# A change to a kernel

A Trainium2 kernel in raw Bass. Each change is traced through the code before it is run; then its result is given, and at the end why.

## The inputs

From the reference program:

~~~python
kernel_name = 'mk_metaformer_d1_conv_nchw256_r4_eb007f'
~~~

The reference program's inputs, by name, type and shape:

~~~text
x: float32 [2, 64, 16, 16]
L0_conv_w_qk: float32 [128, 64]
L0_conv_g_qk: float32 [128]
L0_conv_b_qk: float32 [128]
L0_conv_m_qk: float32 [128]
L0_conv_v_qk: float32 [128]
L0_conv_w_v: float32 [64, 64]
L0_conv_g_v: float32 [64]
L0_conv_b_v: float32 [64]
L0_conv_m_v: float32 [64]
L0_conv_v_v: float32 [64]
L0_conv_w_p: float32 [64, 64]
L0_conv_g_p: float32 [64]
L0_conv_b_p: float32 [64]
L0_conv_m_p: float32 [64]
L0_conv_v_p: float32 [64]
L0_ffn_Wr: float32 [64, 8]
L0_ffn_br: float32 [8]
L0_ffn_ln_g: float32 [8, 64]
L0_ffn_ln_b: float32 [8, 64]
L0_ffn_W1: float32 [8, 64, 256]
L0_ffn_b1: float32 [8, 256]
L0_ffn_W2: float32 [8, 256, 64]
L0_ffn_b2: float32 [8, 64]
~~~

## The kernel

This version passes the check below. Parts that the changes do not touch are left out, as marked.

~~~python
from contextlib import ExitStack
import numpy as np
import concourse.bass as bass
from concourse import mybir
F32 = mybir.dt.float32
F32R = mybir.dt.float32r
BF16 = mybir.dt.bfloat16
U32 = mybir.dt.uint32
ALU = mybir.AluOpType
ACT = mybir.ActivationFunctionType
AX = mybir.AxisListType
P = 128
B, C, N = 2, 64, 256
HEADS, HD = 8, 8
AREAS = 4
T = N // AREAS
HALVES = 2
NH = N // HALVES
AH = AREAS // HALVES
HP = HEADS // 2
E, HID = 8, 256
CH = E * HID // P
CE = HID // P
EP = E // 2
# ... lines 25 to 28 left out
MEAN_D = IDENT + P
HMASK = MEAN_D + 1
IOTA = HMASK + HEADS
QSCALE = IOTA + E
FOLD = QSCALE + 8
BMASK = FOLD + C
NCONST = BMASK + B
# ... lines 36 to 47 stand in the diff
def bias_col(p, k, i):
    return (p * CE + k) * 2 + i
def metaformer(nc, x_split, x_double, consts, params, wqkv, wproj, w1, w2, out):
    ctx = ExitStack()
    with ctx:
        def sb(name, shape, dt=F32):
            return ctx.enter_context(nc.sbuf_tensor(name, shape, dt))
        def sem(name):
            return ctx.enter_context(nc.semaphore(name))
        xs = sb("xs", [P, N + P + B])
        xd = sb("xd", [P, B, N])
# ... lines 59 to 65 stand in the diff
        w2s = sb("w2s", [P, CH, C])
        warm = sb("warm", [P, P], BF16)
        neghalf = sb("neghalf", [P, 4])
        xc = sb("xc", [P, N])
        sq = sb("sq", [P, N])
        vare = sb("vare", [P, HALVES, B])
        rstd = sb("rstd", [P, HALVES, B])
        xn = sb("xn", [P, N])
        ks = sb("ks", [P, N])
        qs = sb("qs", [P, N])
        kr = sb("kr", [P, N])
# ... lines 77 to 83 stand in the diff
        bnst0 = sb("bnst0", [P, 8])
        bnms = sb("bnms", [P, 4])
        bnst = sb("bnst", [P, 8])
        ptot = sb("ptot", [P, 1])
        cpt = sb("cpt", [P, 1])
        rowmax = sb("rowmax", [P, 2, HEADS])
        sdif = sb("sdif", [P, 2, HEADS, T])
        prob = sb("prob", [P, 2, HEADS * T])
        rsum = sb("rsum", [P, AREAS, HEADS])
        rz = sb("rz", [P, AREAS, HEADS])
# ... lines 94 to 97 left out
        xc2 = sb("xc2", [P, HALVES, B, NH])
        sq2 = sb("sq2", [P, HALVES, B, NH])
        var2 = sb("var2", [P, HALVES, 2, B])
        rstd2 = sb("rstd2", [P, HALVES, 2, B])
        xn2 = sb("xn2", [P, HALVES, B * NH])
        lgs = sb("lgs", [P, HALVES, B, E])
        lg = sb("lg", [P, HALVES, B, E])
        top = sb("top", [P, HALVES, B, 8])
        topi = sb("topi", [P, HALVES, B, 8], U32)
        dif = sb("dif", [P, HALVES, B])
# ... lines 108 to 120 stand in the diff
        XC = [bank[7], bank[6]]
        VARB = [bank[5], bank[4]]
        RB = [bank[3], bank[2]]
        QP = [bank[0], bank[4]]
# ... lines 125 to 163 stand in the diff
            sp.dma_start(xs[:, :], x_split).then_inc(l_xs, 16)
            sp.dma_start(par[:, :], params).then_inc(l_par, 16)
            sp.dma_start(wq[:, :, :], wqkv).then_inc(l_wq, 16)
            sp.dma_start(cst[:, :], consts).then_inc(l_cst, 16)
            sp.dma_start(wp[:, :], wproj).then_inc(l_wp, 16)
            sp.dma_start(w1s[:, :], w1).then_inc(l_w1, 16)
# ... lines 170 to 175 stand in the diff
        @block.gpsimd
        def _(pool):
# ... lines 178 to 184 stand in the diff
                pool.wait_ge(v_bn, 1)
                pool.tensor_tensor(bnr[:, :], bnv[:, :], neghalf[:, :], ALU.pow)\
                    .then_inc(g_bnr, 1)
            def norm1(f):
# ... lines 189 to 209 stand in the diff
                                   neghalf[:, 0:B], ALU.pow).then_inc(g_rstd2, 1)
            def k_masked(a):
                pool.wait_ge(l_cst, 16)
                pool.wait_ge(a_kaff, 1)
                pool.tensor_tensor(
# ... lines 215 to 247 stand in the diff
                act.wait_ge(g_warm, 1)
                act.activation(tiny[:, :], warm[:, 0:1], ACT.Exp)
            def squares1(f):
                act.wait_ge(p_xc, f + 1)
# ... lines 252 to 254 left out
            def k_out(f):
                act.wait_ge(p_k, f + 1)
                act.wait_ge(v_bn, 5)
                act.activation(ks[:, f * NH:(f + 1) * NH], KP[f][:, 0:NH], ACT.Copy, scale=bnst[:, 1:2])\
                    .then_inc(a_ks, 1)
            def q_out(f):
                act.wait_ge(p_q, f + 1)
                act.wait_ge(v_bn, 5)
                act.activation(qs[:, f * NH:(f + 1) * NH], QP[f][:, 0:NH], ACT.Copy, scale=bnst[:, 0:1])\
                    .then_inc(a_qs, 1)
            def k_shifted():
# ... lines 266 to 283 stand in the diff
                        a = AH * f + i
                        act.activation(vblk[rows, HP * a:HP * (a + 1), cols],
                                       VP[f][i * T:(i + 1) * T, 0:P].rearrange("p (a c) -> p a c", c=32)[:, :, cols],
                                       ACT.Copy).then_inc(a_v, 1)
            def exp(a):
                act.wait_ge(v_sub, a + 1)
                if a >= 2:
                    act.wait_ge(p_t, a - 1)
# ... lines 292 to 294 left out
            def turned(a):
                act.wait_ge(p_t, a + 1)
                if a >= 2:
                    act.wait_ge(p_o, a - 1)
                act.activation(probT[:, a % 2].rearrange("p h i -> p (h i)"), PT[a % 2][:, :],
                               ACT.Copy).then_inc(a_pt, 1)
            def inverse_sums(f):
                act.wait_ge(p_rz, f + 1)
                act.wait_ge(p_o, AH * (f + 1))
                act.activation(rzs[:, f, :], OT[f][:, AH * P:2 * AH * P], ACT.Copy,
                               scale=bnst[:, 2:3]).then_inc(a_rzs, 1)
# ... lines 306 to 312 stand in the diff
                    act.activation(wps[:, b].rearrange("p k o -> p (k o)"), MISC[:, 0:2 * P], ACT.Copy,
                                   scale=cst[:, BMASK + b:BMASK + b + 1]).then_inc(a_wps, 1)
            def squares2(f):
                act.wait_ge(p_xc2, f + 1)
                act.wait_ge(v_ptot, 2)
                act.activation(sq2[:, f].rearrange("p b n -> p (b n)"), XC2[f][:, 0:B * NH],
                               ACT.Square, bias=cpt[:, 0:1]).then_inc(a_sq2, 1)
            def tanh(f):
                act.wait_ge(v_top, 5 * f + 5)
# ... lines 322 to 337 stand in the diff
                               bias=cpt[:, 0:1]).then_inc(xc2_ready, 1)
            def gelu_table():
                act.activation(tiny[:, :], warm[:, 0:1], ACT.Gelu)
            exp_table()
            squares1(0)
# ... lines 343 to 349 stand in the diff
            v_blocks(0)
# ... lines 351 to 357 stand in the diff
            turned(1)
            inverse_sums(0)
            exp(2)
            squares2(0)
            centred2(0)
            turned(2)
            exp(3)
            turned(3)
# ... lines 366 to 377 stand in the diff
            gelu(1, 2)
            gelu(1, 3)
        @block.vector
        def _(dve):
            def bn_variance():
                dve.wait_ge(l_par, 16)
                dve.tensor_scalar(bnv[:, :], par[:, VAR:VAR + 4], EPS_BN, None, ALU.add).then_inc(v_bn, 1)
            def bn_scale():
                dve.wait_ge(g_bnr, 1)
# ... lines 387 to 401 left out
            def centred1(f):
                dve.wait_ge(p_xc, f + 1)
                if f == 0:
                    dve.wait_ge(a_sq, 1)
                dve.tensor_copy(xc[:, f * NH:(f + 1) * NH], XC[f][:, 0:NH]).then_inc(v_xc, 1)
            def variance1(f):
                dve.wait_ge(p_var, f + 1)
                dve.tensor_scalar(vare[:, f, :], VARB[f][:, 0:B], EPS_C, None, ALU.add)\
                    .then_inc(v_vare, 1)
            def normed1(f):
                dve.wait_ge(p_rb, f + 1)
                dve.wait_ge(v_xc, 2)
                dve.tensor_tensor(xn[:, f * NH:(f + 1) * NH], xc[:, f * NH:(f + 1) * NH],
                                  RB[f][:, 0:NH], ALU.mult).then_inc(v_xn, 1)
            def k_scaled(f):
                dve.wait_ge(a_ks, f + 1)
                dve.wait_ge(p_rb, f + 1)
                dve.tensor_tensor(kr[:, f * NH:(f + 1) * NH], ks[:, f * NH:(f + 1) * NH], RB[f][:, 0:NH],
                                  ALU.mult).then_inc(v_kr, 1)
            def q_scaled(f):
                dve.wait_ge(a_qs, f + 1)
                dve.wait_ge(p_rb, f + 1)
                dve.tensor_tensor(qr[:, f * NH:(f + 1) * NH], qs[:, f * NH:(f + 1) * NH], RB[f][:, 0:NH],
                                  ALU.mult).then_inc(v_qr, 1)
            def k_masked(a):
                dve.wait_ge(v_kr, a // AH + 1)
                dve.scalar_tensor_tensor(
                    out=kmask[:, a], in0=kr[:, None, a * T:(a + 1) * T].broadcast_to((P, HEADS, T)),
                    scalar=bnst[:, 5:6], in1=cst[:, HMASK:HMASK + HEADS, None].broadcast_to((P, HEADS, T)),
                    op0=ALU.add, op1=ALU.mult).then_inc(v_kmask, 1)
# ... lines 432 to 435 left out
            def score_sub(a):
# ... lines 437 to 439 left out
                dve.tensor_tensor(sdif[:, a % 2], S[a % 2][:, :].rearrange("p (h j) -> p h j", h=HEADS),
                                  rowmax[:, a % 2, :, None].broadcast_to((P, HEADS, T)),
                                  ALU.subtract).then_inc(v_sub, 1)
            def prob_sum(a):
                dve.wait_ge(a_p, a + 1)
                dve.tensor_reduce(rsum[:, a, :], prob[:, a % 2, :].rearrange("p (h j) -> p h j", h=HEADS),
                                  AX.X, ALU.add).then_inc(v_sum, 1)
            def prob_inverse(f):
                areas = slice(AH * f, AH * (f + 1))
                dve.wait_ge(v_sum, AH * (f + 1))
                dve.reciprocal(rz[:, areas, :], rsum[:, areas, :]).then_inc(v_rz, 1)
            def prob_spread(f):
                areas = slice(AH * f, AH * (f + 1))
                dve.wait_ge(v_rz, f + 1)
                dve.tensor_copy(rzw[:, areas].rearrange("p a h r -> p (a h) r"),
                                rz[:, areas, :].rearrange("p a h -> p (a h)")[:, :, None]
                                .broadcast_to((P, AH * HEADS, P // HEADS))).then_inc(rzw_ready, 1)
            def normalise(f):
                dve.wait_ge(p_o, AH * (f + 1))
                dve.wait_ge(a_rzs, f + 1)
                dve.tensor_tensor(on[:, f].rearrange("p a b i -> p (a b i)"), OT[f][:, 0:AH * P],
                                  rzs[:, f, :], ALU.mult).then_inc(v_on, 1)
            def variance2(f):
                dve.wait_ge(p_var2, f + 1)
                dve.tensor_scalar(var2[:, f, 0, :], ROUT[f][:, AT[f]:AT[f] + B], 1.0 + EPS_T, EPS_T * EPS_T,
                                  ALU.mult, ALU.add).then_inc(v_var2, 1)
                dve.tensor_scalar(var2[:, f, 1, :], ROUT[f][:, AT[f]:AT[f] + B], EPS_T, None, ALU.add)\
                    .then_inc(v_var2, 1)
            def normed2(f):
                dve.wait_ge(p_rb2, f + 1)
                dve.wait_ge(xc2_ready, f + 1)
                dve.tensor_tensor(xn2[:, f, :], xc2[:, f].rearrange("p b n -> p (b n)"),
                                  XC2[f][:, 0:B * NH], ALU.mult).then_inc(v_xn2, 1)
            def router1(f):
                dve.wait_ge(p_lg, f + 1)
                dve.wait_ge(g_rstd2, 2 * f + 2)
                dve.tensor_tensor(lgs[:, f], ROUT[f][:, AT[f] + 64:AT[f] + 64 + B * E]
                                  .rearrange("p (b e) -> p b e", b=B),
                                  rstd2[:, f, 1, :, None].broadcast_to((P, B, E)), ALU.mult)\
                    .then_inc(v_lg, 1)
            def router2(f):
                dve.wait_ge(v_lg, 2 * f + 1)
                dve.tensor_tensor(lg[:, f], lgs[:, f], par[:, None, BR:BR + E].broadcast_to((P, B, E)),
                                  ALU.add).then_inc(v_lg, 1)
            def router3(f):
                dve.wait_ge(v_lg, 2 * f + 2)
                for b in range(B):
                    dve.max(top[:, f, b, :], lg[:, f, b, :]).then_inc(v_top, 1)
            def router4(f):
                dve.wait_ge(v_top, 5 * f + 2)
                for b in range(B):
                    dve.max_index(topi[:, f, b, :], top[:, f, b, :], lg[:, f, b, :]).then_inc(v_top, 1)
                dve.tensor_tensor(dif[:, f, :], top[:, f, :, 0], top[:, f, :, 1], ALU.subtract)\
                    .then_inc(v_top, 1)
            def router5(f):
                dve.wait_ge(v_top, 5 * f + 5)
                for i in range(2):
# ... lines 497 to 541 stand in the diff
                    .then_inc(v_ptot, 1)
                dve.tensor_copy(cpt[:, :], MISC[:, 386:387]).then_inc(v_ptot, 1)
            bn_variance()
            centred1(1)
# ... lines 546 to 568 left out
            prob_spread(0)
            score_max(2)
            score_sub(2)
            normalise(0)
# ... lines 573 to 582 stand in the diff
            router2(0)
# ... lines 584 to 629 stand in the diff
                pe.wait_ge(g_warm, 1)
                for _ in range(WARM):
                    fill(bank[0])
            def fill_later():
# ... lines 634 to 637 left out
            def centre1(f):
                pe.wait_ge(l_xs, 16)
                pe.matmul(XC[f][:, 0:NH], xs[:, CENTER:CENTER + P], xs[:, f * NH:(f + 1) * NH],
                          start=True, stop=True).then_inc(p_xc, 1)
            def var1_rows(f):
                pe.wait_ge(a_sq, f + 1)
                pe.matmul(VARB[f][:, 0:B], sq[:, f * NH:(f + 1) * NH], xs[:, MEAN_B:MEAN_B + B],
                          start=True, stop=True).then_inc(p_var, 1)
            def spread1(f):
                pe.wait_ge(l_cst, 16)
                pe.wait_ge(g_rstd, f + 1)
                for b in range(B):
                    mm = pe.matmul(RB[f][b * C:(b + 1) * C, 0:NH], rstd[:, f, b:b + 1].broadcast_to((P, C)),
                                   ident, start=True, stop=True)
                mm.then_inc(p_rb, 1)
            def project_k(f):
# ... lines 654 to 657 left out
                pe.matmul(KP[f][:, 0:NH], wq[:, 1, :], xc[:, f * NH:(f + 1) * NH], start=True, stop=True)\
                    .then_inc(p_k, 1)
            def project_q(f):
# ... lines 661 to 664 left out
                pe.matmul(QP[f][:, 0:NH], wq[:, 0, :], xc[:, f * NH:(f + 1) * NH], start=True, stop=True)\
                    .then_inc(p_q, 1)
            def project_v(f):
                pe.wait_ge(l_wq, 16)
                pe.wait_ge(v_xn, f + 1)
                pe.wait_ge(v_xc, 2)
                pe.wait_ge(a_sq, 2)
# ... lines 672 to 687 stand in the diff
                    pe.wait_ge(v_xn, a + 1)
                    pe.wait_ge(v_kr, a + 1)
                    pe.wait_ge(v_qr, a + 1)
                else:
                    pe.wait_ge(a_pt, a - 1)
                for h in range(HP):
                    mm = pe.transpose(PT[a % 2][:, h * P:(h + 1) * P], prob[:, a % 2, h * P:(h + 1) * P], ident)
                mm.then_inc(p_t, 1)
            def attend(a):
                f, i = a // AH, a % AH
                pe.wait_ge(a_pt, a + 1)
# ... lines 699 to 706 stand in the diff
                mm.then_inc(p_o, 1)
            def inverse_rows(f):
                pe.wait_ge(rzw_ready, f + 1)
# ... lines 710 to 716 stand in the diff
                mm.then_inc(p_rz, 1)
            def scale_wp():
                pe.wait_ge(wpr_ready, 1)
                pe.wait_ge(l_cst, 16)
                pe.wait_ge(a_v, 2 * AH)
                pe.matmul(MISC[:, 0:P], wpr[:, :], xs[0:C, None, CENTER:CENTER + C].broadcast_to((C, 2, C)),
                          start=True, stop=True)
                pe.matmul(MISC[:, P:2 * P], wpr[:, :], cst[0:C, None, FOLD:FOLD + C].broadcast_to((C, 2, C)),
                          start=True, stop=True).then_inc(p_wps, 1)
            def shift_of_v():
# ... lines 727 to 730 left out
                pe.matmul(MISC[:, 386:387], xs[:, CENTER:CENTER + P], bnst[:, 7:8], start=False, stop=True)\
                    .then_inc(p_pt, 1)
            def centre_residual(f):
# ... lines 734 to 736 left out
                else:
                    pe.wait_ge(a_v, 2 * AH * HALVES)
                pe.matmul(XC2[f][:, 0:B * NH], xs[:, CENTER:CENTER + P],
                          xd[:, :, f * NH:(f + 1) * NH], start=True, stop=False)
            def centre_projected(f):
                pe.wait_ge(a_wps, 2)
                pe.wait_ge(v_on, f + 1)
                for b in range(B):
                    mm = pe.matmul(XC2[f][:, b * NH:(b + 1) * NH], wps[:, b, 0, :], on[:, f, :, b, :],
                                   start=False, stop=(b == B - 1))
                mm.then_inc(p_xc2, 1)
            def var2_rows(f):
# ... lines 749 to 751 left out
                for b in range(B):
                    mm = pe.matmul(ROUT[f][:, AT[f] + b:AT[f] + b + 1], sq2[:, f, b, :], cst[:, MEAN_D:MEAN_D + 1],
                                   start=True, stop=True)
                mm.then_inc(p_var2, 1)
            def spread2(f):
                pe.wait_ge(g_rstd2, 2 * f + 1)
                pe.wait_ge(xc2_ready, f + 1)
                if f == 1:
                    pe.wait_ge(v_lg, 3)
                for b in range(B):
                    mm = pe.transpose(XC2[f][:, b * NH:(b + 1) * NH],
                                      rstd2[:, f, 0, b:b + 1].broadcast_to((P, P)), ident)
                mm.then_inc(p_rb2, 1)
            def logits(f):
                pe.wait_ge(xc2_ready, f + 1)
                pe.wait_ge(v_var2, 2 * f + 2)
                for b in range(B):
# ... lines 769 to 794 stand in the diff
                if n == 1:
                    pe.wait_ge(a_pt, AREAS)
                for k in range(CE):
# ... lines 798 to 844 stand in the diff
            fill(bank[2])
            var1_rows(0)
            var1_rows(1)
            project_k(0)
# ... lines 849 to 852 left out
            fill(bank[2])
            fill(bank[2])
            fill(bank[2])
            spread1(1)
            scores(0)
            scores(1)
            project_v(0)
# ... lines 860 to 878 stand in the diff
            turn(2)
            var2_rows(0)
# ... lines 881 to 919 stand in the diff
    first = np.zeros((P, P + B), np.float32)
    first[:, 0:P] = np.eye(P) - same / C
    first[:, P:P + B] = (row[:, None] // C == np.arange(B)) / C
    c = np.zeros((P, NCONST), np.float32)
# ... lines 924 to 930 stand in the diff
    c[:, BMASK:BMASK + B] = (row[:, None] // HD) % B == np.arange(B)
    return first, c
def kernel(**inputs):
    import concourse.bacc as bacc
    from concourse.bass_utils import run_bass_kernel_spmd
    a = {k.replace("L0_", ""): np.asarray(v) for k, v in inputs.items()}
    x = a["x"].reshape(B, C, N)
    split = lambda v: np.tile(v, 2)
    head = lambda v: np.repeat(v.reshape(HEADS, 1, HD), B, 1).reshape(P)
    par = np.zeros((P, NPAR), np.float32)
    for col, kind in ((GAMMA, "g"), (BETA, "b"), (MEAN, "m"), (VAR, "v")):
        qk = a[f"conv_{kind}_qk"]
        par[:, col] = split(qk[:C])
        par[:, col + 1] = split(qk[C:])
        par[:, col + 2] = head(a[f"conv_{kind}_v"])
# ... lines 946 to 954 stand in the diff
    wqkv = np.zeros((B, C, 3, P), np.float32)
    wv = np.zeros((B, C, HEADS, B, HD), np.float32)
    for b in range(B):
        wqkv[b, :, 0, b * C:(b + 1) * C] = a["conv_w_qk"][:C].T
# ... lines 959 to 964 stand in the diff
        "x_double": np.tile(x.transpose(1, 0, 2), (2, 1, 1)),
# ... lines 966 to 972 stand in the diff
    arrays = {k: np.ascontiguousarray(v) for k, v in arrays.items()}
    nc = bacc.Bacc("TRN2", target_bir_lowering=False, num_devices=1)
    aps = [nc.dram_tensor(k, v.shape, F32, kind="ExternalInput").ap() for k, v in arrays.items()]
    out = nc.dram_tensor("out", (P, N), F32, kind="ExternalOutput").ap()
# ... lines 977 to 980 left out
~~~

## The check

Each version is built for the chip and then run in the instruction-level simulator with its race detector on. The run must end, and the outputs must be finite and agree with the reference within bounds. A version can fail by a data race, a semaphore race, a deadlock, NaN or inf, wrong values, a read of memory that it has not written, or a refusal by the build. The simulator fills memory that was never written with NaN and refuses most reads of bytes that still belong to an earlier tile. The race detector takes semaphore waits and drains, with what follows from them, as order. Queue order serves between TensorE's matmuls and transposes, except in the row-tile case below; on another engine it does not order a compute instruction's write after an earlier compute instruction's read, whatever the distance. It also counts as data races, when nothing orders them, two engines on one PSUM bank and 32-partition quadrant, reads included; two matmuls from different row tiles of one tiling mode into one bank and quadrant; and two Pool instructions in which different Q7 cores both read or both write the same 16 partitions, the cores being counted from each operand's start partition. A wait on an engine's compute instruction covers its earlier compute instructions. Most reads of SBUF or PSUM bytes last written under another tensor's name are refused, padding included.

## Change 1, to the kernel above

~~~diff
--- before.py
+++ after.py
@@ -36,12 +36,10 @@
 GAMMA, BETA, MEAN, VAR = 0, 4, 8, 12
 LNG = 16
 LNB = LNG + EP
-B2 = LNB + E
-B1 = B2 + EP
+B1 = LNB + EP
 BR = B1 + CH
 WR = BR + E
 NPAR = WR + E
-G_RING = 4
 WARM = 6
 def chunk(p, k, i):
     return (p + i * EP) * CE + k
@@ -59,7 +57,7 @@
         cst = sb("cst", [P, NCONST])
         par = sb("par", [P, NPAR])
         wq = sb("wq", [P, 3, P])
-        wp = sb("wp", [C, P])
+        wp = sb("wp", [C, P + C])
         wpr = sb("wpr", [C, P])
         wps = sb("wps", [P, B, 2, P])
         w1s = sb("w1s", [P, EP * HID])
@@ -77,7 +75,7 @@
         qr = sb("qr", [P, N])
         kaff = sb("kaff", [P, AH, T])
         kmask = sb("kmask", [P, AREAS, HEADS, T])
-        qblk = sb("qblk", [P, AREAS, B, T])
+        qaff = sb("qaff", [P, N])
         vblk = sb("vblk", [P, AREAS * HP, 32])
         bnv = sb("bnv", [P, 4])
         bnr = sb("bnr", [P, 4])
@@ -108,13 +106,12 @@
         th = sb("th", [P, HALVES, B])
         g12 = sb("g12", [P, HALVES, 2, B])
         eq = sb("eq", [P, HALVES, 2, B, E])
-        gate = sb("gate", [P, HALVES, B, E, C])
-        gateT = sb("gateT", [P, HALVES, EP, B * NH])
-        w1g = sb("w1g", [P, EP * HID])
-        cb = sb("cb", [P, CH])
-        hg = sb("hg", [P, G_RING, CE, 2, B * NH])
-        yg = sb("yg", [P, HALVES, EP, B * NH])
-        acc = sb("acc", [P, HALVES, 3, B * NH])
+        eqs = sb("eqs", [P, HALVES, 2, B, E])
+        gate = sb("gate", [P, HALVES, 2, B, E])
+        gsm = sb("gsm", [E, HALVES, B * NH])
+        gates = sb("gates", [P, HALVES, EP, 2, B * NH])
+        xe = sb("xe", [P, HALVES, EP, B * NH])
+        hg = sb("hg", [P, HALVES * EP, CE, 2, B * NH])
         res = sb("res", [P, HALVES, NH])
         tiny = sb("tiny", [P, 1])
         bank = [ctx.enter_context(nc.psum_tensor(f"bank{i}", [P, 512], F32)) for i in range(8)]
@@ -125,39 +122,37 @@
         KP = [bank[1], bank[5]]
         VP = [bank[7], bank[6]]
         S = [bank[0], bank[1]]
-        BIAS = bank[5][:, 0:CH]
         PT = [bank[3], bank[2]]
         OT = [bank[4], bank[5]]
         MISC = bank[7]
         XC2 = [bank[7], bank[6]]
         ROUT = [bank[4], bank[6]]
         AT = [0, 2 * P]
-        GATE = bank[7]
+        GATE = [bank[7], bank[7]]
         H = [[bank[0], bank[1]], [bank[2], bank[3]]]
-        Y = [bank[4], bank[5]]
-        FIN = [bank[6], bank[7]]
+        FIN = [bank[4], bank[5]]
         ident = cst[:, IDENT:IDENT + P]
         (l_xs, l_cst, l_par, l_wq, l_wp, l_xd, l_w1, l_w2) = (
             sem("l_" + n) for n in ("xs", "cst", "par", "wq", "wp", "xd", "w1", "w2"))
         stored = sem("stored")
-        (p_xc, p_var, p_rb, p_q, p_k, p_v, p_pt, p_s, p_t, p_o, p_rz, p_cb, p_wps, p_xc2, p_var2,
-         p_rb2, p_lg, p_gate, p_h, p_y, p_fin) = (sem("p_" + n) for n in (
-            "xc", "var", "rb", "q", "k", "v", "ptot", "s", "t", "o", "rz", "cb", "wps", "xc2",
-            "var2", "rb2", "lg", "gate", "h", "y", "fin"))
+        (p_xc, p_var, p_rb, p_q, p_k, p_v, p_pt, p_s, p_t, p_o, p_rz, p_wps, p_xc2, p_var2,
+         p_rb2, p_lg, p_gate, p_h, p_fin) = (sem("p_" + n) for n in (
+            "xc", "var", "rb", "q", "k", "v", "ptot", "s", "t", "o", "rz", "wps", "xc2",
+            "var2", "rb2", "lg", "gate", "h", "fin"))
         (a_sq, a_ks, a_qs, a_kaff, a_q, a_v, a_wps, a_p, a_pt, a_rzs, a_sq2, a_th, a_g) = (sem("a_" + n) for n in (
             "sq", "ks", "qs", "kaff", "q", "v", "wps", "prob", "probT", "rzs", "sq2", "tanh", "gelu"))
         (v_xc, v_vare, v_xn, v_bn, v_kr, v_qr, v_kmask, v_ptot, v_max, v_sub, v_sum, v_rz, v_on, v_var2,
-         v_xn2, v_lg, v_top, v_g12, v_eq, v_cb, v_yg, v_res) = (
+         v_xn2, v_lg, v_top, v_eq, v_eqs, v_gate, v_gsm, v_res) = (
             sem("v_" + n) for n in (
                 "xc", "vare", "xn", "bn", "kr", "qr", "kmask", "ptot", "max", "sub", "sum", "rz", "on",
-                "var2", "xn2", "lg", "top", "g12", "eq", "cb", "yg", "res"))
+                "var2", "xn2", "lg", "top", "eq", "eqs", "gate", "gsm", "res"))
         (xc2_ready, wpr_ready, rzw_ready) = (sem(n) for n in ("xc2_ready", "wpr_ready", "rzw_ready"))
-        gate_spread = [sem(f"gate_spread{i}") for i in range(2)]
-        pairs_added = [sem(f"pairs_added{f}") for f in range(HALVES)]
-        gate_turned = [sem(f"gate_turned{i}") for i in range(2)]
-        (g_warm, g_neg, g_zero, g_rstd, g_bnr, g_kmask, g_w1g, g_rstd2) = (
+        xe_ready = [sem(f"xe_ready{n}") for n in range(HALVES * EP)]
+        gate_landed = [sem(f"gate_landed{n}") for n in range(HALVES * EP)]
+        gated = [[sem(f"gated{n}_{k}") for k in range(CE)] for n in range(HALVES * EP)]
+        (g_warm, g_neg, g_zero, g_rstd, g_bnr, g_kmask, g_rstd2) = (
             sem("g_" + n) for n in (
-                "warm", "neg", "zero", "rstd", "bnr", "kmask", "w1g", "rstd2"))
+                "warm", "neg", "zero", "rstd", "bnr", "kmask", "rstd2"))
         block = ctx.enter_context(nc.Block())
         @block.sync
         def _(sp):
@@ -170,6 +165,13 @@
             sp.dma_start(xd[:, :, :], x_double).then_inc(l_xd, 16)
             sp.dma_start(w2s[:, :, :], w2).then_inc(l_w2, 16)
             for f in range(HALVES):
+                sp.wait_ge(v_gsm, f + 1)
+                for p in range(EP):
+                    for i in range(2):
+                        e = p + i * EP
+                        sp.dma_start(gates[:, f, p, i, :], gsm[e:e + 1, f, None, :].broadcast_to((1, P, B * NH)))\
+                            .then_inc(gate_landed[f * EP + p], 16)
+            for f in range(HALVES):
                 sp.wait_ge(v_res, f + 1)
                 sp.dma_start(out[:, f * NH:(f + 1) * NH], res[:, f, :]).then_inc(stored, 16)
             sp.wait_ge(stored, 16 * HALVES)
@@ -178,7 +180,6 @@
             def zeros():
                 pool.memset(warm[:, :], 0.0).then_inc(g_warm, 1)
                 pool.memset(neghalf[:, :], -0.5).then_inc(g_neg, 1)
-                pool.memset(qblk[:, :, :, :], 0.0).then_inc(g_zero, 1)
                 pool.memset(vblk[:, :, :], 0.0).then_inc(g_zero, 1)
             def bn_inverse():
                 pool.wait_ge(g_neg, 1)
@@ -189,21 +190,6 @@
                 pool.wait_ge(v_vare, f + 1)
                 pool.tensor_tensor(rstd[:, f], vare[:, f], neghalf[:, 0:B], ALU.pow)\
                     .then_inc(g_rstd, 1)
-            def w1_scaled(p):
-                if p == 0:
-                    pool.wait_ge(l_par, 16)
-                    pool.wait_ge(l_w1, 16)
-                cols = slice(p * HID, (p + 1) * HID)
-                pool.tensor_scalar(w1g[:, cols], w1s[:, cols], par[:, LNG + p:LNG + p + 1], 1.0,
-                                   ALU.mult, ALU.mult).then_inc(g_w1g, 1)
-            def gates_spread(f, i):
-                pool.wait_ge(v_eq, 4 * f + 4)
-                experts = slice(i * E // 2, (i + 1) * E // 2)
-                shape = (P, B, E // 2, C)
-                pool.tensor_tensor(gate[:, f, :, experts, :],
-                                   eq[:, f, 0, :, experts, None].broadcast_to(shape),
-                                   eq[:, f, 1, :, experts, None].broadcast_to(shape), ALU.add)\
-                    .then_inc(gate_spread[i], 1)
             def norm2(f, i):
                 pool.wait_ge(v_var2, 2 * f + i + 1)
                 pool.tensor_tensor(rstd2[:, f, i], var2[:, f, i],
@@ -215,33 +201,33 @@
                     kmask[:, a], kaff[:, None, a - AH, :].broadcast_to((P, HEADS, T)),
                     cst[:, HMASK:HMASK + HEADS, None].broadcast_to((P, HEADS, T)), ALU.mult)\
                     .then_inc(g_kmask, 1)
-            def added(f, i):
-                pool.wait_ge(v_yg, f * EP + i + 2)
-                if i > 0:
-                    pool.wait_ge(pairs_added[f], i)
-                pool.tensor_tensor(acc[:, f, i, :], acc[:, f, i - 1, :] if i else yg[:, f, 0, :], yg[:, f, i + 1, :],
-                                  ALU.add).then_inc(pairs_added[f], 1)
+            def expert_input(f, p):
+                pool.wait_ge(v_xn2, f + 1)
+                pool.tensor_scalar(xe[:, f, p, :], xn2[:, f, :], par[:, LNG + p:LNG + p + 1],
+                                   par[:, LNB + p:LNB + p + 1], ALU.mult, ALU.add)\
+                    .then_inc(xe_ready[f * EP + p], 1)
+            def hidden_gated(f, p, k):
+                n = f * EP + p
+                pool.wait_ge(gate_landed[n], 32)
+                pool.wait_ge(a_g, 2 * CE * n + 2 * (k + 1))
+                pool.tensor_tensor(hg[:, n, k], hg[:, n, k], gates[:, f, p], ALU.mult).then_inc(gated[n][k], 1)
             zeros()
             bn_inverse()
             norm1(0)
             norm1(1)
-            w1_scaled(0)
-            w1_scaled(1)
             k_masked(2)
             k_masked(3)
-            w1_scaled(2)
-            w1_scaled(3)
             norm2(0, 0)
             norm2(0, 1)
-            gates_spread(0, 0)
-            gates_spread(0, 1)
             norm2(1, 0)
             norm2(1, 1)
-            gates_spread(1, 0)
-            gates_spread(1, 1)
-            added(0, 0)
-            added(0, 1)
-            added(0, 2)
+            hidden_gated(0, 0, 1)
+            hidden_gated(0, 1, 1)
+            hidden_gated(0, 2, 1)
+            hidden_gated(0, 3, 1)
+            hidden_gated(1, 0, 1)
+            hidden_gated(1, 1, 1)
+            hidden_gated(1, 2, 1)
         @block.scalar
         def _(act):
             def exp_table():
@@ -266,18 +252,13 @@
                 act.wait_ge(v_kr, 2)
                 act.activation(kaff[:, :, :].rearrange("p a j -> p (a j)"), kr[:, NH:2 * NH], ACT.Identity,
                                bias=bnst[:, 5:6]).then_inc(a_kaff, 1)
-            def q_blocks(f):
+            def q_shifted(f):
                 act.wait_ge(v_qr, f + 1)
-                act.wait_ge(g_zero, 2)
-                for b in range(B):
-                    rows = slice(b * C, (b + 1) * C)
-                    act.activation(qblk[rows, AH * f:AH * (f + 1), b, :],
-                                   qr[rows, f * NH:(f + 1) * NH].rearrange("p (a i) -> p a i", a=AH),
-                                   ACT.Identity, bias=bnst[rows, 4:5])\
-                        .then_inc(a_q, 1)
+                act.activation(qaff[:, f * NH:(f + 1) * NH], qr[:, f * NH:(f + 1) * NH],
+                               ACT.Identity, bias=bnst[:, 4:5]).then_inc(a_q, 1)
             def v_blocks(f):
                 act.wait_ge(p_v, f + 1)
-                act.wait_ge(g_zero, 2)
+                act.wait_ge(g_zero, 1)
                 for i in range(AH):
                     for h in range(2):
                         rows, cols = slice(h * T, (h + 1) * T), slice(16 * h, 16 * h + 16)
@@ -306,7 +287,7 @@
             def projection_scale():
                 act.wait_ge(l_wp, 16)
                 act.wait_ge(v_bn, 5)
-                act.activation(wpr[:, :], wp[:, :], ACT.Copy, scale=bnst[0:C, 3:4]).then_inc(wpr_ready, 1)
+                act.activation(wpr[:, :], wp[:, 0:P], ACT.Copy, scale=bnst[0:C, 3:4]).then_inc(wpr_ready, 1)
             def scaled_wp():
                 act.wait_ge(p_wps, 1)
                 for b in range(B):
@@ -322,16 +303,12 @@
                 act.activation(th[:, f, :], dif[:, f, :], ACT.Tanh, scale=0.5).then_inc(a_th, 1)
             def gelu(f, p):
                 n = f * EP + p
-                if n == 0:
-                    act.wait_ge(v_cb, 1)
-                if n >= G_RING:
-                    act.wait_ge(p_y, n - G_RING + 1)
                 act.wait_ge(p_h, n + 1)
                 for k in range(CE):
                     for i in range(2):
                         c = bias_col(p, k, i)
-                        act.activation(hg[:, n % G_RING, k, i, :], H[n % 2][i][:, k * B * NH:(k + 1) * B * NH],
-                                       ACT.Gelu, bias=cb[:, c:c + 1]).then_inc(a_g, 1)
+                        act.activation(hg[:, n, k, i, :], H[n % 2][i][:, k * B * NH:(k + 1) * B * NH],
+                                       ACT.Gelu, bias=par[:, B1 + c:B1 + c + 1]).then_inc(a_g, 1)
             def centred2(f):
                 act.wait_ge(p_xc2, f + 1)
                 act.activation(xc2[:, f].rearrange("p b n -> p (b n)"), XC2[f][:, 0:B * NH], ACT.Identity,
@@ -343,7 +320,7 @@
             squares1(1)
             k_out(0)
             q_out(0)
-            q_blocks(0)
+            q_shifted(0)
             k_out(1)
             q_out(1)
             projection_scale()
@@ -351,7 +328,7 @@
             scaled_wp()
             exp(0)
             k_shifted()
-            q_blocks(1)
+            q_shifted(1)
             v_blocks(1)
             exp(1)
             turned(0)
@@ -366,12 +343,12 @@
             gelu_table()
             inverse_sums(1)
             tanh(0)
-            gelu(0, 0)
             centred2(1)
             squares2(1)
+            tanh(1)
+            gelu(0, 0)
             gelu(0, 1)
             gelu(0, 2)
-            tanh(1)
             gelu(0, 3)
             gelu(1, 0)
             gelu(1, 1)
@@ -497,45 +474,35 @@
                     dve.tensor_tensor(eq[:, f, i], cst[:, None, IOTA:IOTA + E].broadcast_to((P, B, E)),
                                       topi[:, f, :, i:i + 1].broadcast_to((P, B, E)), ALU.is_equal)\
                         .then_inc(v_eq, 1)
-            def gates1(f):
+            def gate_parts(f):
+                dve.wait_ge(v_eq, 2 * f + 2)
+                dve.tensor_tensor(eqs[:, f, 0], eq[:, f, 0], eq[:, f, 1], ALU.add).then_inc(v_eqs, 1)
+                dve.tensor_tensor(eqs[:, f, 1], eq[:, f, 0], eq[:, f, 1], ALU.subtract).then_inc(v_eqs, 1)
+            def gates_made(f):
                 dve.wait_ge(a_th, f + 1)
-                dve.tensor_scalar(g12[:, f, 0, :], th[:, f, :], 0.5, 0.5, ALU.mult, ALU.add)\
-                    .then_inc(v_g12, 1)
-                dve.tensor_scalar(g12[:, f, 1, :], th[:, f, :], -0.5, 0.5, ALU.mult, ALU.add)\
-                    .then_inc(v_g12, 1)
-            def gates2(f):
-                dve.wait_ge(v_g12, 2 * f + 2)
-                for i in range(2):
-                    dve.wait_ge(v_eq, 4 * f + 2)
-                    dve.tensor_tensor(eq[:, f, i], eq[:, f, i],
-                                      g12[:, f, i, :, None].broadcast_to((P, B, E)), ALU.mult)\
-                        .then_inc(v_eq, 1)
-            def gates_turned(f, i):
-                dve.wait_ge(p_gate, 2 * f + i + 1)
-                dve.tensor_copy(gateT[:, f, 2 * i:2 * i + 2, :].rearrange("p e n -> p (e n)"),
-                                GATE[:, :]).then_inc(gate_turned[i], 1)
-            def mix(f, p):
+                dve.wait_ge(v_eqs, 2 * f + 2)
+                for b in range(B):
+                    dve.scalar_tensor_tensor(out=gate[:, f, 0, b, :], in0=eqs[:, f, 1, b, :], scalar=th[:, f, b:b + 1],
+                                             in1=eqs[:, f, 0, b, :], op0=ALU.mult, op1=ALU.add)\
+                        .then_inc(v_gate, 1)
+            def gates_turned(f):
+                dve.wait_ge(p_gate, f + 1)
+                dve.tensor_scalar(gsm[:, f, :], GATE[f][0:E, 0:B * NH], 0.5, None, ALU.mult).then_inc(v_gsm, 1)
+            def expert_input(f, p):
+                dve.wait_ge(v_xn2, f + 1)
+                dve.tensor_scalar(xe[:, f, p, :], xn2[:, f, :], par[:, LNG + p:LNG + p + 1],
+                                  par[:, LNB + p:LNB + p + 1], ALU.mult, ALU.add)\
+                    .then_inc(xe_ready[f * EP + p], 1)
+            def hidden_gated(f, p, k):
                 n = f * EP + p
-                dve.wait_ge(p_y, n + 1)
-                dve.wait_ge(gate_turned[p // 2], f + 1)
-                dve.scalar_tensor_tensor(out=yg[:, f, p, :], in0=Y[n % 2][:, 0:B * NH],
-                                         scalar=par[:, B2 + p:B2 + p + 1],
-                                         in1=gateT[:, f, p, :], op0=ALU.add, op1=ALU.mult)\
-                    .then_inc(v_yg, 1)
-            def added(f, i):
-                dve.wait_ge(v_yg, f * EP + i + 2)
-                if i > 0:
-                    dve.wait_ge(pairs_added[f], i)
-                dve.tensor_tensor(acc[:, f, i, :], acc[:, f, i - 1, :] if i else yg[:, f, 0, :], yg[:, f, i + 1, :],
-                                  ALU.add).then_inc(pairs_added[f], 1)
+                dve.wait_ge(gate_landed[n], 32)
+                dve.wait_ge(a_g, 2 * CE * n + 2 * (k + 1))
+                dve.tensor_tensor(hg[:, n, k], hg[:, n, k], gates[:, f, p], ALU.mult).then_inc(gated[n][k], 1)
             def result(f):
-                dve.wait_ge(p_fin, 1 + 2 * f)
+                dve.wait_ge(p_fin, f + 1)
                 dve.scalar_tensor_tensor(out=res[:, f, :], in0=FIN[f][:, 0:NH], scalar=ptot[:, 0:1],
                                          in1=xs[:, f * NH:(f + 1) * NH], op0=ALU.add, op1=ALU.add)\
                     .then_inc(v_res, 1)
-            def bias_sum():
-                dve.wait_ge(p_cb, 1)
-                dve.tensor_tensor(cb[:, :], BIAS, par[:, B1:B1 + CH], ALU.add).then_inc(v_cb, 1)
             def projected_shift():
                 dve.wait_ge(p_pt, 1)
                 dve.tensor_scalar(ptot[:, :], MISC[:, 384:385], bnst[:, 7:8], None, ALU.add)\
@@ -573,10 +540,13 @@
             score_max(3)
             score_sub(3)
             variance2(0)
-            bias_sum()
             prob_sum(2)
             router1(0)
             normed2(0)
+            expert_input(0, 0)
+            expert_input(0, 1)
+            expert_input(0, 2)
+            expert_input(0, 3)
             prob_sum(3)
             prob_inverse(1)
             prob_spread(1)
@@ -584,46 +554,37 @@
             router3(0)
             router4(0)
             router5(0)
-            gates1(0)
-            gates2(0)
+            gate_parts(0)
+            gates_made(0)
             normalise(1)
             variance2(1)
             router1(1)
             normed2(1)
+            expert_input(1, 0)
+            expert_input(1, 1)
+            expert_input(1, 2)
+            expert_input(1, 3)
             router2(1)
             router3(1)
             router4(1)
             router5(1)
-            gates_turned(0, 0)
-            mix(0, 0)
-            gates1(1)
-            gates2(1)
-            gates_turned(0, 1)
-            mix(0, 1)
-            mix(0, 2)
-            gates_turned(1, 0)
-            mix(0, 3)
-            gates_turned(1, 1)
-            mix(1, 0)
-            mix(1, 1)
-            added(1, 0)
-            mix(1, 2)
-            added(1, 1)
-            mix(1, 3)
+            gate_parts(1)
+            gates_turned(0)
+            hidden_gated(0, 0, 0)
+            gates_made(1)
+            hidden_gated(0, 1, 0)
+            hidden_gated(0, 2, 0)
+            hidden_gated(0, 3, 0)
+            gates_turned(1)
+            hidden_gated(1, 0, 0)
+            hidden_gated(1, 1, 0)
+            hidden_gated(1, 2, 0)
+            hidden_gated(1, 3, 0)
+            hidden_gated(1, 3, 1)
             result(0)
             result(1)
         @block.tensor
         def _(pe):
-            def expert_bias(c):
-                if c == 0:
-                    pe.wait_ge(l_w1, 16)
-                    pe.wait_ge(l_par, 16)
-                    pe.wait_ge(a_ks, 2)
-                p = c // CE
-                mm = pe.matmul(BIAS[:, 2 * c:2 * c + 2], w1s[:, c * P:(c + 1) * P],
-                               par[:, LNB + 2 * p:LNB + 2 * p + 2], start=True, stop=True)
-                if c == EP * CE - 1:
-                    mm.then_inc(p_cb, 1)
             def fill(scratch):
                 pe.matmul(scratch[:, :], warm[:, :], warm[:, 0:1].broadcast_to((P, 512)), start=True, stop=True)
             def warm_up():
@@ -672,16 +633,17 @@
                 pe.matmul(VP[f][:, 0:P], xn[:, f * NH:(f + 1) * NH], wq[:, 2, :], start=True, stop=True)\
                     .then_inc(p_v, 1)
             def scores(a):
+                pe.wait_ge(a_q, a // AH + 1)
                 if a < 2:
-                    pe.wait_ge(a_q, B)
                     pe.wait_ge(v_kmask, a + 1)
                 else:
-                    pe.wait_ge(a_q, 2 * B)
                     pe.wait_ge(v_sub, a - 1)
                     pe.wait_ge(g_kmask, a - 1)
-                pe.matmul(S[a % 2][:, :], qblk[:, a].rearrange("p b i -> p (b i)"),
-                          kmask[:, a].rearrange("p h j -> p (h j)"), start=True, stop=True)\
-                    .then_inc(p_s, 1)
+                for b in range(B):
+                    rows = slice(b * C, (b + 1) * C)
+                    mm = pe.matmul(S[a % 2][rows, :], qaff[rows, a * T:(a + 1) * T],
+                                   kmask[rows, a].rearrange("p h j -> p (h j)"), start=True, stop=True)
+                mm.then_inc(p_s, 1)
             def turn(a):
                 pe.wait_ge(a_p, a + 1)
                 if a < 2:
@@ -699,8 +661,6 @@
                 pe.wait_ge(a_v, 2 * AH * (f + 1))
                 if a == 0:
                     pe.wait_ge(a_qs, 2)
-                if a == AH:
-                    pe.wait_ge(v_cb, 1)
                 for h in range(HP):
                     mm = pe.matmul(OT[f][32 * h:32 * h + 32, i * P:(i + 1) * P], vblk[:, a * HP + h, :],
                                    probT[:, a % 2, h, :], start=True, stop=True)
@@ -710,7 +670,7 @@
                 if f == 0:
                     pe.wait_ge(a_qs, 2)
                 else:
-                    pe.wait_ge(v_cb, 1)
+                    pe.wait_ge(a_ks, 2)
                 for i in range(AH):
                     mm = pe.transpose(OT[f][:, (AH + i) * P:(AH + i + 1) * P],
                                       rzw[:, AH * f + i].rearrange("p h r -> p (h r)"), ident)
@@ -769,26 +729,20 @@
                     mm = pe.matmul(ROUT[f][:, AT[f] + 64 + b * E:AT[f] + 64 + (b + 1) * E], xc2[:, f, b, :],
                                    par[:, WR:WR + E], start=True, stop=True)
                 mm.then_inc(p_lg, 1)
-            def gate_rows(f, i):
-                pe.wait_ge(gate_spread[i], f + 1)
-                if f == 0 and i == 0:
+            def gate_rows(f):
+                pe.wait_ge(v_gate, 2 * f + 2)
+                if f == 0:
                     pe.wait_ge(v_xn2, 1)
-                elif i == 0:
-                    pe.wait_ge(gate_turned[1], f)
                 else:
-                    pe.wait_ge(gate_turned[0], f + 1)
-                for p in range(2 * i, 2 * i + 2):
-                    for b in range(B):
-                        mm = pe.transpose(GATE[:, ((p % 2) * B + b) * NH:((p % 2) * B + b + 1) * NH],
-                                          gate[:, f, b, 2 * p:2 * p + 2, :].rearrange("p e c -> p (e c)"), ident)
+                    pe.wait_ge(v_gsm, 1)
+                for b in range(B):
+                    mm = pe.transpose(GATE[f][0:E, b * NH:(b + 1) * NH], gate[:, f, 0, b, :], ident)
                 mm.then_inc(p_gate, 1)
             def hidden(f, p):
                 n = f * EP + p
-                if f == 0:
-                    pe.wait_ge(g_w1g, p + 1)
-                if p == 0:
-                    pe.wait_ge(v_xn2, f + 1)
+                pe.wait_ge(xe_ready[n], 1)
                 if n == 0:
+                    pe.wait_ge(l_w1, 16)
                     pe.wait_ge(v_sub, AREAS)
                 if n >= 2:
                     pe.wait_ge(a_g, 2 * CE * (n - 1))
@@ -798,47 +752,34 @@
                     for i in range(2):
                         rows = slice(i * C, (i + 1) * C)
                         c = (p * CE + k) * P
-                        mm = pe.matmul(H[n % 2][i][:, k * B * NH:(k + 1) * B * NH], w1g[rows, c:c + P],
-                                       xn2[rows, f, :], start=True, stop=True)
+                        mm = pe.matmul(H[n % 2][i][:, k * B * NH:(k + 1) * B * NH], w1s[rows, c:c + P],
+                                       xe[rows, f, p, :], start=True, stop=True)
                 mm.then_inc(p_h, 1)
             def expert_out(f, p):
                 n = f * EP + p
                 if n == 0:
                     pe.wait_ge(l_w2, 16)
+                for k in range(CE):
+                    pe.wait_ge(gated[n][k], 1)
+                    for i in range(2):
+                        for b in range(B):
+                            mm = pe.matmul(FIN[f][b * C:(b + 1) * C, 0:NH], w2s[:, chunk(p, k, i), :],
+                                           hg[:, n, k, i, b * NH:(b + 1) * NH], start=False,
+                                           stop=(p == EP - 1 and k == CE - 1 and i == 1))
+                if p == EP - 1:
+                    mm.then_inc(p_fin, 1)
+            def projected_rows(f):
+                pe.wait_ge(v_on, f + 1)
+                if f == 0:
                     pe.wait_ge(v_lg, 1)
-                elif n == 1:
-                    pe.wait_ge(v_on, 2)
-                else:
-                    pe.wait_ge(v_yg, n - 1)
-                for k in range(CE):
-                    pe.wait_ge(a_g, 2 * CE * n + 2 * (k + 1))
-                    for i in range(2):
-                        mm = pe.matmul(Y[n % 2][i * C:(i + 1) * C, 0:B * NH], w2s[:, chunk(p, k, i), :],
-                                       hg[:, n % G_RING, k, i, :], start=(k == 0), stop=(k == CE - 1))
-                mm.then_inc(p_y, 1)
-            def projected_rows(f):
-                if f == 0:
-                    pe.wait_ge(v_xn2, 2)
-                    pe.wait_ge(v_lg, 3)
-                else:
-                    pe.wait_ge(gate_turned[1], 2)
                 for b in range(B):
                     pe.matmul(FIN[f][b * C:(b + 1) * C, 0:NH], wps[:, b, 1, 0:C], on[:, f, :, b, :],
                               start=True, stop=False)
-            def sum_rows(f, i):
-                if f == 0:
-                    pe.wait_ge(pairs_added[f], EP - 1)
-                    pairs = acc[:, f, EP - 2, :]
-                elif i == 0:
-                    pe.wait_ge(pairs_added[f], EP - 2)
-                    pairs = acc[:, f, EP - 3, :]
-                else:
-                    pe.wait_ge(v_yg, EP * (f + 1))
-                    pairs = yg[:, f, EP - 1, :]
-                for b in range(B):
-                    mm = pe.matmul(FIN[f][b * C:(b + 1) * C, 0:NH], cst[:, FOLD:FOLD + C],
-                                   pairs[:, b * NH:(b + 1) * NH], start=False, stop=(i == 1))
-                mm.then_inc(p_fin, 1)
+            def shift_rows(f):
+                pe.wait_ge(v_gsm, f + 1)
+                for b in range(B):
+                    pe.matmul(FIN[f][b * C:(b + 1) * C, 0:NH], wp[0:E, P:P + C], gsm[:, f, b * NH:(b + 1) * NH],
+                              start=False, stop=False)
             warm_up()
             centre1(0)
             centre1(1)
@@ -860,19 +801,13 @@
             project_v(1)
             scale_wp()
             fill_later()
-            for c in range(0, 3):
-                expert_bias(c)
             shift_of_v()
             turn(0)
             scores(2)
-            for c in range(3, 5):
-                expert_bias(c)
             scores(3)
             centre_residual(0)
             turn(1)
             attend(0)
-            for c in range(5, EP * CE):
-                expert_bias(c)
             attend(1)
             inverse_rows(0)
             centre_projected(0)
@@ -881,39 +816,36 @@
             logits(0)
             spread2(0)
             turn(3)
-            hidden(0, 0)
             attend(2)
             attend(3)
             inverse_rows(1)
             centre_residual(1)
-            hidden(0, 1)
             centre_projected(1)
-            expert_out(0, 0)
             var2_rows(1)
-            hidden(0, 2)
             logits(1)
             spread2(1)
+            hidden(0, 0)
+            hidden(0, 1)
+            gate_rows(0)
+            projected_rows(0)
+            expert_out(0, 0)
+            hidden(0, 2)
+            shift_rows(0)
             expert_out(0, 1)
-            gate_rows(0, 0)
-            gate_rows(0, 1)
             hidden(0, 3)
             expert_out(0, 2)
+            gate_rows(1)
             hidden(1, 0)
             expert_out(0, 3)
-            gate_rows(1, 0)
-            gate_rows(1, 1)
+            projected_rows(1)
             hidden(1, 1)
             expert_out(1, 0)
+            shift_rows(1)
             hidden(1, 2)
             expert_out(1, 1)
-            projected_rows(0)
-            sum_rows(0, 1)
-            projected_rows(1)
             hidden(1, 3)
             expert_out(1, 2)
             expert_out(1, 3)
-            sum_rows(1, 0)
-            sum_rows(1, 1)
 def shape_constants():
     row = np.arange(P)
     same = row[:, None] // C == row[None, :] // C
@@ -924,7 +856,7 @@
     c[:, IDENT:IDENT + P] = np.eye(P)
     c[:, MEAN_D] = 1.0 / P
     c[:, HMASK:HMASK + HEADS] = (row[:, None] % C) // HD == np.arange(HEADS)
-    c[:, IOTA:IOTA + E] = np.arange(E).reshape(2, EP).T.reshape(E)
+    c[:, IOTA:IOTA + E] = np.arange(E)
     c[:, QSCALE:QSCALE + 8] = 1.0
     c[:, [QSCALE, QSCALE + 4]] = HD ** -0.5
     c[:, FOLD:FOLD + C] = row[:, None] % C == np.arange(C)
@@ -946,9 +878,7 @@
         par[:, col + 3] = split(a[f"conv_{kind}_p"])
     pairs = lambda v: v.reshape(2, EP, *v.shape[1:])
     par[:, LNG:LNG + EP] = pairs(a["ffn_ln_g"]).transpose(0, 2, 1).reshape(P, EP)
-    for i in range(2):
-        par[i * C:(i + 1) * C, LNB + i:LNB + E:2] = pairs(a["ffn_ln_b"])[i].T
-    par[:, B2:B2 + EP] = pairs(a["ffn_b2"]).transpose(0, 2, 1).reshape(P, EP)
+    par[:, LNB:LNB + EP] = pairs(a["ffn_ln_b"]).transpose(0, 2, 1).reshape(P, EP)
     par[:, B1:B1 + CH] = pairs(a["ffn_b1"]).reshape(2, EP, CE, P).transpose(3, 1, 2, 0).reshape(P, CH)
     par[:, BR:BR + E] = a["ffn_br"]
     par[:C, WR:WR + E] = a["ffn_Wr"]
@@ -959,6 +889,9 @@
         wqkv[b, :, 1, b * C:(b + 1) * C] = a["conv_w_qk"][C:].T
         wv[b, :, :, b, :] = a["conv_w_v"].T.reshape(C, HEADS, HD)
     wqkv[:, :, 2, :] = wv.reshape(B, C, P)
+    wproj = np.zeros((C, P + C), np.float32)
+    wproj[:, :P] = np.repeat(a["conv_w_p"].reshape(C, HEADS, 1, HD), B, 2).reshape(C, P)
+    wproj[:E, P:] = a["ffn_b2"]
     first, rest = shape_constants()
     arrays = {
         "x_split": np.concatenate([x.reshape(P, N), first], 1),
@@ -966,7 +899,7 @@
         "consts": rest,
         "params": par,
         "wqkv": wqkv.reshape(P, 3, P),
-        "wproj": np.repeat(a["conv_w_p"].reshape(C, HEADS, 1, HD), B, 2).reshape(C, P),
+        "wproj": wproj,
         "w1": pairs(a["ffn_W1"]).transpose(0, 2, 1, 3).reshape(P, EP * HID),
         "w2": a["ffn_W2"].reshape(CH, P, C).transpose(1, 0, 2),
     }
~~~

### Trace

**Step 1. The hunks in order.**
- Params layout: B2 is dropped and `B1 = LNB + EP`; G_RING is gone.
- `wp` grows to [C, P + C]. `qblk` becomes `qaff` [P, N].
- New buffers are `eqs`, `gate` [P,2,2,2,8], `gsm` [8,2,256], `gates` and `xe`. `hg` has 8 slots. `gateT`, `w1g`, `cb`, `yg` and `acc` go.
- BIAS and Y go. GATE is bank 7 for both halves. FIN moves to banks 4 and 5.
- Semaphores: p_cb, p_y, v_g12, v_cb, v_yg, g_w1g and the gate and pair ones go. v_eqs, v_gate, v_gsm, `xe_ready`, `gate_landed` and `gated` come.
- SP: 16 broadcast DMAs gsm→gates.
- Pool: one memset, w1 scaling, gate spreading and adds go; `hidden_gated` k=1 comes.
- ACT: `q_shifted`, g_zero ≥ 1, `wp[:, 0:P]`, gelu bias from `par`, tanh(1) earlier.
- DVE: gate arithmetic, `expert_input`, `hidden_gated`, `result` on p_fin f+1.
- PE: `scores` in two row tiles, expert_bias removed, gate_rows, hidden, expert_out, projected_rows and shift_rows reworked, new order.
- Host: IOTA natural, LNB packed by pair, b2 stored inside wproj.

**Step 2. Names, columns, space.** The p list has 19 targets and 19 strings, v has 22 and 22, g has 7 and 7. Params columns are LNG 16, LNB 20, B1 24, BR 40, WR 48, NPAR 56, with no overlap. Printed semaphores come to about 105, under the 256 on the core, of which some are reserved. SBUF: `hg` 32 KiB, `gates` 16 KiB and `xe` 8 KiB replace about 50 KiB of removed buffers, so growth is small.

**Step 3. Scores.** Are the two half-array matmuls equal to the block-diagonal one, and legal? For b=1, operands `qaff[64:128, a*64:...]` and `kmask[64:128, a]` (512 columns) give K=64, M=64 at S rows 64..127. Row b*64+i matches the former (b i) order. The two row tiles write one bank but quadrants 0-1 against 2-3, so no row-tile clash arises. `pe.wait_ge(a_q, a // AH + 1)` gives 1,1,2,2, and q_shifted increments once per half. Banks 0 and 1 held QP[0] and KP[0]; their ACT reads precede q_shifted(0), so a_q ≥ 1 covers them. scores(2) waits v_sub ≥ 1. Later hidden(0,0) puts row tile 0 over bank 0 quadrants 2-3, last written by row tile 64, but `pe.wait_ge(v_sub, AREAS)` follows a DVE read of those matmuls.

**Step 4. Removed bank 5 waits.** Is KP[1] in bank 5 read before attend(2) writes OT[1]? attend(2) waits a_v ≥ 8, from v_blocks(1), which follows k_out(1) on ACT. That wait covers the read. inverse_rows(1) also waits a_ks ≥ 2. No BIAS reader remains.

**Step 5. Lost waits on inputs.** PE no longer waits l_par, yet logits reads `par[:, WR...]`. Its v_var2 wait follows DVE, whose bn_variance waited l_par. The gelu bias read follows p_h, xe_ready and DVE in the same way. `wp` for shift_rows: ACT waited l_wp before wpr_ready, on which PE waits in scale_wp. hidden(0,0) now waits l_w1 itself. With one g_zero increment left, v_blocks waits 1.

**Step 6. Gate arithmetic.** v_eq reaches 2 then 4; the wait is 2f+2. v_eqs likewise, and v_gate gains B=2 per half. gate = th·(e0−e1)+(e0+e1), halved in gates_turned: e0(1+th)/2 + e1(1−th)/2, the old g12 weights. With natural IOTA, column e is expert e. The transpose takes [128,8] to `GATE[f][0:E, ...]`, and only those eight rows are read.
Bank 7's former readers: normed2(0) gives v_xn2 ≥ 1, itself after xc2_ready, and squares2(0) precedes centred2(0) on ACT. gate_rows(1) waits v_gsm ≥ 1, the read of the first half.

**Step 7. Broadcast DMA.** Is the source legal? `gsm[e:e+1, f, None, :].broadcast_to((1, P, B * NH))` has one partition in dim 0, then step 0 count 128, then 256 contiguous elements. The Trainium skill's DMA rules allow a source to repeat and forbid later dims that step partitions; a zero step steps none. The destination is [128,256] with the same element count. Whether the builder objects to the extra unit dimension is not shown; no printed line rejects it. Two DMAs share each `gate_landed[n]`; the wait is for 32, the full total, so no partial count can meet it. `gsm` and `gates` bytes are never rewritten.

**Step 8. Hidden and gating.** hidden n=0: row tile 0 writes bank 0 and row tile 64 writes bank 1, each 2×256 columns. n=1 uses banks 3 and 2 after a_pt ≥ 4; n=2 waits a_g ≥ 4; n=7 waits a_g ≥ 24. `hg[:, n]` has its own slot, so no ring reuse exists. hidden_gated waits a_g ≥ 4n+2(k+1): n=0 gives 2 and 4, n=7 gives 30 and 32, matching gelu's k-then-i order. Pool does k=1 for n=0..6, DVE does k=0 for all and (1,3,1): each of the 16 `gated` semaphores rises once. Pool operands all start at partition 0, so cores stay on their own partitions.

**Step 9. Accumulation in FIN.** FIN[0] is bank 4. `projected_rows(0)` starts the group after v_on ≥ 1 (OT[0] read, inverse_sums(0) before it) and v_lg ≥ 1 (router1(0), with variance2(0) earlier on DVE). Its two start=True matmuls cover separate quadrants, so neither clears the other. expert_out and shift_rows use start=False, and nothing else starts in bank 4 afterwards. FIN[1] starts after v_on ≥ 2 and after inverse_rows(1). shift_rows has K=8 from partition 0, row tile 0 of a smaller mode; expert_out has K=128, so no two row tiles of one mode meet there. b2[e,c]·gate[e] summed, plus W2 on gated hidden values, equals the gated expert output. chunk(p,k,i), DMA row e = p+i·EP and `pairs` agree on the expert.

**Step 10. Deadlock.** ACT runs tanh(0), centred2(1), squares2(1), tanh(1), then gelu(0,0). tanh(1) needs v_top 10, hence logits(1) and spread2(1), both issued by PE before hidden(0,0). DVE gates_made(0) needs tanh(0), which follows inverse_sums(1); that needs prob_spread(1), earlier on DVE. gates_turned(0) needs gate_rows(0), issued after two hiddens with no gate wait. gate_rows(1) needs gates_made(1), which follows hidden_gated(0,0,0): gelu(0,0) and SP's first batch, both already reachable. expert_out(1,0) needs gates_turned(1) and v_gsm 2, after gate_rows(1). The last, gated[7][1], is DVE's final gating before result. p_fin gives 1 and 2. No cycle appears.

**Step 11. Weighing.** No fault was found. The riskiest new access is the SBUF row broadcast into `gates`, ordered by `sp.wait_ge(v_gsm, f + 1)` and `wait_ge(gate_landed[n], 32)`; what stays open is the builder's acceptance of its shape. Second is FIN in reused banks 4 and 5, closed by `pe.wait_ge(v_on, f + 1)` and `pe.wait_ge(v_lg, 1)`. The forecast is a pass.

Verdict before the run: it passes the check (chance of passing: 86 in 100).

### Result

The version passed the check.

## Why change 1 passed

A near version deadlocked:

~~~text
DeadlockException: Deadlock detected!
simulate(): machine quiescent with 21 timeline(s) still parked — deadlock:
  Core 0: DVE waits for PE, PE waits for DVE.
  Core 0: DVE is stuck at I-379 (TensorScalarPtr, kernel.py:490): p_gate (Sem125) is 0 and must be >= 1. PE I-6
~~~

From that version to this one:

~~~diff
--- before.py
+++ after.py
@@ -344,10 +344,10 @@
             inverse_sums(1)
             tanh(0)
-            gelu(0, 0)
             centred2(1)
             squares2(1)
+            tanh(1)
+            gelu(0, 0)
             gelu(0, 1)
             gelu(0, 2)
-            tanh(1)
             gelu(0, 3)
             gelu(1, 0)
@@ -557,5 +557,4 @@
             gate_parts(0)
             gates_made(0)
-            gates_turned(0)
             normalise(1)
             variance2(1)
@@ -571,10 +570,11 @@
             router5(1)
             gate_parts(1)
+            gates_turned(0)
             hidden_gated(0, 0, 0)
             gates_made(1)
-            gates_turned(1)
             hidden_gated(0, 1, 0)
             hidden_gated(0, 2, 0)
             hidden_gated(0, 3, 0)
+            gates_turned(1)
             hidden_gated(1, 0, 0)
             hidden_gated(1, 1, 0)
~~~

The riskiest place is the in-order streams around the new gate transposes. `gates_turned(0)` blocks DVE on `p_gate` ≥ 1, and PE issues `gate_rows(0)` only after `centre_projected(1)`, which needs `v_on` ≥ 2 from `normalise(1)`. Here `normalise(1)`, `variance2(1)`, `router1(1)` and `normed2(1)` all precede `gates_turned(0)`, so PE can reach the transpose.

The near version put `gates_turned(0)` ahead of `normalise(1)`. DVE then waited for PE and PE for DVE. This fits the message: "p_gate (Sem125) is 0 and must be >= 1". The PE wait is cut off; it is likely `v_on` in `centre_projected(1)`.

By the code, two further cycles sat behind it, neither shown by a run. `gates_turned(1)` stood before `hidden_gated(0, 2, 0)`, while `gate_rows(1)` is issued after `expert_out(0, 2)`, which needs that gating. And `gelu(0, 0)` stood before `centred2(1)` and `squares2(1)`, while `hidden(0, 0)` follows `var2_rows(1)`, `logits(1)` and `spread2(1)`, which need them. The new order removes both.

The deciding rule comes from the code and the message: a wait blocks everything later in its stream, so its producer must not be queued behind work that the blocked stream still owes.

On a chip. No chip run of this version is shown, and a pass in the simulator leaves that open.

The trace in hindsight. The forecast was right. Step 10 decided it, and its account of ACT is the full one: `tanh(1)` and both bank 6 readers stand before `gelu(0,0)`. On DVE it is thin. It says `gate_rows(0)` is "issued after two hiddens with no gate wait" but never sets `gates_turned(0)` against `normalise(1)`, which `centre_projected(1)` needs. For `gate_rows(1)` it leaves out that `expert_out(0, 2)` stands ahead and needs `hidden_gated(0, 2, 0)`. Recounting gives 105 semaphores, 16 `gated` increments and `a_g` waits of 30 and 32, as written. The pass settles the doubt in step 7: the builder accepts the `(1, P, B * NH)` broadcast source.

To carry over. When a change adds a round trip between two engines' in-order streams, list for each new wait every instruction queued ahead of its producer, and check that none of them needs work queued behind that wait.
